# A change to a kernel

A Trainium2 kernel in Tile for eight cores. Each change is traced through the code before it is run; then its result is given, and at the end why.

## The inputs

From the reference program:

~~~python
kernel_name = 'mk_hybrid_d1_jaxref_r4_b17724'
~~~

The reference program's inputs, by name, type and shape, before any split over the cores:

~~~text
L0_attn_a_x: bfloat16 [4, 2048, 256]
L0_attn_a_Wq: bfloat16 [256, 256]
L0_attn_a_Wk: bfloat16 [256, 256]
L0_attn_a_Wv: bfloat16 [256, 256]
L0_attn_a_Wo: bfloat16 [256, 256]
L0_attn_b_Wq: bfloat16 [256, 256]
L0_attn_b_bq: bfloat16 [256]
L0_attn_b_Wk: bfloat16 [256, 256]
L0_attn_b_bk: bfloat16 [256]
L0_attn_b_Wv: bfloat16 [256, 256]
L0_attn_b_bv: bfloat16 [256]
L0_ffn_W_r: bfloat16 [256, 256]
L0_ffn_W_k: bfloat16 [256, 256]
L0_ffn_W_v: bfloat16 [256, 256]
L0_ffn_mu_r: bfloat16 [256]
L0_ffn_mu_k: bfloat16 [256]
~~~

## The kernel

This version passes the check below.

~~~python
import numpy as np
from contextlib import ExitStack
import concourse.bass as bass
import concourse.tile as tile
from concourse import mybir
from concourse.libnrt import CoreAddress
from concourse.replica_groups import get_dma_mask_from_physical, logical_to_physical_core_id
AF = mybir.ActivationFunctionType
ALU = mybir.AluOpType
AX = mybir.AxisListType
f32 = mybir.dt.float32
i32 = mybir.dt.int32
bf = mybir.dt.bfloat16
POOL = mybir.EngineType.Pool
D = 256
T = 2048
NB = 16
EPS = 1e-5
NEG = -30000.0
WARM = 384
def input_shard_spec():
    ab = ("core_a", "core_b")
    return {
        "L0_attn_a_x": (ab, None, None),
        "L0_attn_a_Wq": ("hbm", None),
        "L0_attn_a_Wk": ("hbm", None),
        "L0_attn_a_Wv": ("hbm", None),
        "L0_attn_a_Wo": (None, "hbm"),
    }
def _bf16(a):
    import ml_dtypes
    return np.asarray(a, dtype=ml_dtypes.bfloat16)
def _tables():
    pos = np.arange(T)
    rows = np.stack([np.ones(T), (pos // 8) * 8, pos % 8]).astype(np.float32)
    sel = np.zeros((8, 3, 2, 256), np.float32)
    for r in range(8):
        g = r & 1
        for i in range(8):
            slope = np.float64(2.0) ** (-8.0 * (8 * g + i + 1) / 16)
            slope = np.float64(np.float32(slope))
            parts = []
            rem = slope
            for _ in range(3):
                p = np.float64(_bf16(rem))
                parts.append(p)
                rem = rem - p
            c0 = (i // 4) * 128 + (i % 4) * 32
            for k, p in enumerate(parts):
                sel[r, 0, 0, c0 + 16 + 2 * k] = p
                sel[r, 0, 0, c0 + 17 + 2 * k] = p
                sel[r, 1, 0, c0 + 22 + 2 * k] = -1
                sel[r, 2, 0, c0 + 23 + 2 * k] = -1
                sel[r, 1, 1, c0 + 16 + 2 * k] = 1
                sel[r, 2, 1, c0 + 17 + 2 * k] = 1
                sel[r, 0, 1, c0 + 22 + 2 * k] = p
                sel[r, 0, 1, c0 + 23 + 2 * k] = p
            sel[r, 0, 1, c0 + 28] = 1
    csel = np.zeros((128, 3, 128), np.float32)
    csum = np.zeros((128, 32), np.float32)
    for j in range(4):
        for e, (c1, c2, c3) in enumerate([(-0.5, -2, 0), (-0.5, 0, 0), (-0.5, 2, 0), (0, 0, 0.125)]):
            csel[32 * j : 32 * j + 16, :, 32 * j + 28 + e] = [c1, c2, c3]
        csum[32 * j : 32 * j + 16, j] = 1
    p = np.arange(128)[:, None]
    j = np.arange(128)[None]
    diag = np.where(p > j, NEG, 0.0)
    jj = np.arange(256)[None]
    maskq = np.where((jj >= p) & (jj <= p + 128), 0.0, NEG)
    cc = np.concatenate([np.arange(64), np.arange(128, 192)])[None]
    keep = (cc >= p % 64) & (cc <= p % 64 + 128)
    tabs = np.concatenate([np.eye(128), diag, diag.T, csel.reshape(128, 384), np.where(keep, 0.0, NEG), keep, maskq, csum], axis=1)
    return rows, sel, tabs
def kernel(tc, ins, outs):
    nc = tc.nc
    with ExitStack() as es:
        const = es.enter_context(tc.sbuf_pool(name="const", bufs=1))
        _build(tc, nc, ins, outs[0], es, const)
def _build(tc, nc, ins, out, es, const):
    rows, sel, tabs = _tables()
    pid = nc.sync.partition_id()
    wk = es.enter_context(tc.sbuf_pool(name="wk", bufs=2))
    pp = es.enter_context(tc.sbuf_pool(name="pp", bufs=4))
    ps_s = es.enter_context(tc.psum_pool(name="ps_s", bufs=3))
    ps_m = es.enter_context(tc.psum_pool(name="ps_m", bufs=1))
    def mm(o, l, r, start=True, stop=True, **kw):
        return nc.tensor.matmul(o, l, r, start=start, stop=stop, skip_group_check=True, **kw)
    def ctile(shape, dt, name, tag=None):
        return const.tile(shape, dt, name=name, tag=tag or name)
    def chain(a, b):
        tc.add_manual_dep(a.ins, b.ins.name, mybir.DependencyInfo(
            mybir.DependencyClass.NoSync, mybir.DependencyReason.SCHED_ONLY), reason="concurrent row or column tiles")
    alt = [0, 0]
    fast = [0]
    keep_warm = [1]
    def misc(shape, dt, name):
        alt[1] += 1
        if alt[0] and alt[1] % 2:
            n = int(np.prod(shape[1:])) * (2 if dt == bf else 4)
            assert n <= 2048
            t = ps_s.tile([128, 4096 // (2 if dt == bf else 4)], dt, name=name + "s", tag="s")
            v = t[0 : shape[0], 0 : n // (2 if dt == bf else 4)]
            if len(shape) == 3:
                v = v.rearrange("p (a b) -> p a b", a=shape[1])
            elif len(shape) == 4:
                v = v.rearrange("p (a b c) -> p a b c", a=shape[1], b=shape[2])
            return v
        return ps_m.tile(shape, dt, name=name, tag="misc")
    V, S, G = nc.vector, nc.scalar, nc.gpsimd
    pend = []
    nxt = []
    def s_tile():
        return ps_s.tile([128, 2, 512], f32, name="s")
    def step(emit_s, emit_pv):
        first = nxt.pop() if nxt else s_tile()
        pend.append((emit_pv, emit_s(first, s_tile())))
        if len(pend) > 1:
            return drain(1)
    def run(steps):
        last = None
        for st in steps:
            last = step(*st) or last
        return last
    def heat(v):
        for j in range(4):
            mm(v[32 * j : 32 * j + 32, :], ident[:, 0:32], wsrc[:, 0 : v.shape[-1]], tile_position=(0, 32 * j))
    def warm():
        t = s_tile()
        heat(t[:, 0, 0:WARM])
        nxt.append(t)
    def drain(n=None):
        last = None
        for _ in range(len(pend) if n is None else n):
            f, st = pend.pop(0)
            last = f(st)
        return last
    x_in = ins["L0_attn_a_x"]
    xr = x_in[0].rearrange("(n p) d -> p n d", p=128)
    x_tm = ctile([128, NB, D], bf, "x_tm", "tA")
    wnat = ctile([128, 3, D], bf, "wnat")
    tabt = ctile([128, tabs.shape[1]], bf, "tabt")
    tabh = nc.inline_tensor(np.ascontiguousarray(_bf16(tabs)), name="tb_tabs")
    prow = ctile([3, T], bf, "prow", "tP")
    prh = nc.inline_tensor(_bf16(rows), name="tb_prow")
    selh = nc.inline_tensor(_bf16(sel.reshape(24, 512)), name="tb_sel")
    selt = ctile([3, 2, 256], bf, "selt")
    nc.sync.dma_start(out=x_tm[:, 0:2, :], in_=xr[:, 0:2, :])
    nc.scalar.dma_start(out=x_tm[:, 2:4, :], in_=xr[:, 2:4, :])
    nc.sync.dma_start(out=tabt[:], in_=tabh[:, :])
    for i, nm in enumerate(["Wq", "Wk", "Wv"]):
        [nc.sync, nc.scalar, nc.sync][i].dma_start(out=wnat[:, i, :], in_=ins["L0_attn_a_" + nm][:, :])
    nc.scalar.dma_start(out=prow[:], in_=prh[:, :])
    nc.sync.dma_start(out=selt[:].rearrange("a b c -> a (b c)"), in_=selh[bass.ds(pid * 3, 3), :])
    for i in range(1, 4):
        nc.scalar.dma_start(out=x_tm[:, 4 * i : 4 * i + 4, :], in_=xr[:, 4 * i : 4 * i + 4, :])
    ident = tabt[:, 0:128]
    mneg = tabt[:, 128:256]
    mnegT = tabt[:, 256:384]
    cselt = [tabt[:, 384 + 128 * i : 512 + 128 * i] for i in range(3)]
    maskt = tabt[:, 768:896].rearrange("p (c e) -> p c e", e=64)
    keept = tabt[:, 896:1024].rearrange("p (c e) -> p c e", e=64)
    maskq = tabt[:, 1024:1280]
    csum = tabt[:, 1280:1312]
    wsrc = ctile([128, 512], bf, "wsrc")
    V.memset(wsrc[:], 0.0)
    def rsqrt(var, n, y, tag):
        v = wk.tile([128, 8], f32, name="ve" + tag)
        u = wk.tile([128, 8], f32, name="u" + tag)
        h = wk.tile([128, 8], i32, name="h" + tag)
        v, u, h = v[:, 0:n], u[:, 0:n], h[:, 0:n]
        V.tensor_scalar(v, var, EPS, None, ALU.add)
        V.tensor_scalar(h, v.bitcast(i32), 1, None, ALU.arith_shift_right)
        V.tensor_scalar(y.bitcast(i32), h, -1.0, float(0x5F3759DF), ALU.mult, ALU.add)
        for _ in range(2):
            V.tensor_tensor(u, v, y, ALU.mult)
            V.scalar_tensor_tensor(u, u, -0.5, y, ALU.mult, ALU.mult)
            V.scalar_tensor_tensor(y, u, 1.5, y, ALU.add, ALU.mult)
    def stats(src, mv, tag):
        st = wk.tile([128, 6], f32, name="st" + tag, bufs=4)
        V.bn_stats(st[:], src)
        V.bn_aggr(mv, st[:])
    def ln_blocks(src, n, dst, tag):
        mv = wk.tile([128, 8, 2], f32, name="mv" + tag)
        rs = wk.tile([128, 8], f32, name="rs" + tag)
        for i in range(n):
            stats(src(i), mv[:, i, :], tag)
        rsqrt(mv[:, 0:n, 1], n, rs[:, 0:n], tag)
        for i in range(n):
            V.tensor_scalar(dst(i), src(i), mv[:, i, 0:1], rs[:, i : i + 1], ALU.subtract, ALU.mult)
    wTp = ctile([128, 2, 2, 256], bf, "wTp")
    wvT = ctile([128, 2, 128], bf, "wvT")
    V.memset(wTp[:], 0.0)
    for c in range(2):
        pt = misc([128, 3, 128], bf, "ptw")
        for i in range(3):
            nc.tensor.transpose(pt[:, i, :], wnat[:, i, c * 128 : (c + 1) * 128], ident)
        dq = wTp[:, c, 0, :].rearrange("p (h e) -> p h e", e=32)[:, :, 0:16]
        dk = wTp[:, c, 1, :].rearrange("p (h e) -> p h e", e=32)[:, :, 0:16]
        S.mul(dq, pt[:, 0, :].rearrange("p (h e) -> p h e", e=16), 0.25)
        S.copy(dk, pt[:, 1, :].rearrange("p (h e) -> p h e", e=16))
        S.copy(wvT[:, c, :], pt[:, 2, :])
    wod = ctile([128, 2, 128], bf, "wod")
    woT = ctile([128, D], bf, "woT")
    nc.scalar.dma_start(out=wod[:], in_=ins["L0_attn_a_Wo"][:, :].rearrange("(a p) d -> p a d", p=128))
    xnT = ctile([128, 2, T], bf, "xnT", "tX")
    QTb = ctile([128, 2, T], bf, "QTb", "tQ")
    QTa = ctile([128, 2, T], bf, "QTa", "tU")
    KTa = ctile([128, 2, T], bf, "KTa", "tW")
    Vaug = ctile([128, NB, 8, 32], bf, "Vaug", "tY")
    mpad = ctile([128, 2, 128], bf, "mpad")
    krun = ctile([1, 2, 4], f32, "krun")
    flags = ctile([1, 8], i32, "flags")
    V.memset(krun[:], 0.0)
    yl = [ctile([128, 2, 7, D], bf, "yl0"), ctile([128, 2, 4, D], bf, "yl1")]
    xl = [ctile([128, 7, D], bf, "xl0"), ctile([128, 4, D], bf, "xl1")]
    gath = tc.dram_tile([4, T, D], bf, name="gath")
    G.memset(mpad[:], 0.0)
    G.memset(Vaug[:, :, :, 16:32], 1.0)
    cc = es.enter_context(
        tc.collective(replica_groups=[list(range(8))], shared_outs=[yl[0][:], yl[1][:], gath[:, :, :]], sems=5))
    sem_y = cc.sems[0:2]
    sem_g = cc.sems[2:5]
    def send(arm, target, dst, src, sem):
        base = arm.logical - arm.logical % 8
        ph = logical_to_physical_core_id(base + target)
        pa = CoreAddress.from_physical(ph)
        mask = get_dma_mask_from_physical(arm.pa.phys, ph)
        cc.remote_dma(dst, src, remote_sem=sem, pid=pa.pnc, routing_id=pa.rid, dma_engine_mask=mask)
    def increments(arm, sender, target):
        base = arm.logical - arm.logical % 8
        a = logical_to_physical_core_id(base + sender)
        b = logical_to_physical_core_id(base + target)
        return bin(get_dma_mask_from_physical(a, b)).count("1")
    def true_max(b, gr):
        w = 128 * (b + 1)
        bs = slice(128 * b, 128 * b + 128)
        col = mpad[:, gr, :].rearrange("p (h e) -> p h e", e=32)[:, :, 28:29]
        for k0 in range(0, w, 512):
            kw = min(512, w - k0)
            ts = [s_tile(), s_tile()]
            for j in range(4):
                r = slice(32 * j, 32 * j + 32)
                mm(ts[j // 2][:, j % 2, 0:kw], QTb[r, gr, bs], KTa[r, gr, k0 : k0 + kw], tile_position=(32 * j, 0))
            for pr in range(2):
                if k0 + kw == w:
                    V.tensor_tensor(ts[pr][:, :, kw - 128 : kw], ts[pr][:, :, kw - 128 : kw],
                                    mnegT.unsqueeze(1).to_broadcast([128, 2, 128]), ALU.add)
                cp = col[:, 2 * pr : 2 * pr + 2, :]
                if k0 == 0:
                    V.tensor_reduce(cp, ts[pr][:, :, 0:kw], AX.X, ALU.max, negate=True)
                else:
                    m2 = wk.tile([128, 2, 1], bf, name="m2")
                    V.tensor_reduce(m2[:], ts[pr][:, :, 0:kw], AX.X, ALU.max, negate=True)
                    V.tensor_tensor(cp, cp, m2[:], ALU.min)
        pc = misc([128, 128], f32, "pcm")
        mm(pc[:], mpad[:, gr, :], ident)
        V.tensor_tensor(QTa[:, gr, bs], pc[:], QTb[:, gr, bs], ALU.add)
    def proj(t):
        sl = slice(512 * t, 512 * t + 512)
        xn = wk.tile([128, 4, D], bf, name="xn")
        ln_blocks(lambda i: x_tm[:, 4 * t + i, :], 4, lambda i: xn[:, i, :], "a")
        for c in range(2):
            pt = misc([128, 512], bf, "ptx")
            for i in range(4):
                nc.tensor.transpose(pt[:, i * 128 : (i + 1) * 128], xn[:, i, c * 128 : (c + 1) * 128], ident)
            (S.copy if t < 2 else V.tensor_copy)(xnT[:, c, sl], pt[:])
            yield
        for gr in range(2):
            gs = slice(128 * gr, 128 * gr + 128)
            pq = misc([128, 512], f32, "pq")
            for c in range(2):
                mm(pq[:], wTp[:, c, 0, gs], xnT[:, c, sl], start=c == 0, stop=False)
            mm(pq[:], selt[:, 0, gs], prow[:, sl], start=False)
            S.copy(QTb[:, gr, sl], pq[:])
            yield
            pk = misc([128, 512], f32, "pk")
            for c in range(2):
                mm(pk[:], wTp[:, c, 1, gs], xnT[:, c, sl], start=c == 0, stop=False)
            mm(pk[:], selt[:, 1, gs], prow[:, sl], start=False)
            S.copy(KTa[:, gr, sl], pk[:])
            yield
    def prep_wo():
        for gr in range(2):
            wop = misc([128, D], bf, "wop")
            nc.tensor.transpose(wop[:, 0:128], wod[:, gr, :], ident)
            V.tensor_copy(woT[:, 128 * gr : 128 * gr + 128], wop[:, 0:128])
            yield
    def proj_v(t):
        pv = misc([128, 4, 128], f32, "pv")
        for i in range(4):
            b = 4 * t + i
            for c in range(2):
                mm(pv[:, i, :], xnT[:, c, b * 128 : (b + 1) * 128], wvT[:, c, :], start=c == 0, stop=c == 1)
        S.copy(Vaug[:, 4 * t : 4 * t + 4, :, 0:16], pv[:].rearrange("p b (h e) -> p b h e", e=16))
        yield
    def stat_a(t):
        sl = slice(512 * t, 512 * t + 512)
        mx = wk.tile([128, 2], bf, name="mx")
        for gr in range(2):
            Ps = wk.tile([128, 3, 512], bf, name="P123")
            V.tensor_tensor(Ps[:, 2, :], KTa[:, gr, sl], KTa[:, gr, sl], ALU.mult)
            if t > 0:
                V.tensor_tensor(Ps[:, 1, :], QTb[:, gr, sl], QTb[:, gr, sl], ALU.mult)
                V.tensor_tensor(Ps[:, 0, :], QTb[:, gr, sl], KTa[:, gr, sl], ALU.mult)
            pc = misc([128, 512], f32, "pc")
            lst = [2] if t == 0 else [0, 1, 2]
            for i in lst:
                mm(pc[:], cselt[i], Ps[:, i, :], start=i == lst[0], stop=i == 2)
            if t > 0:
                V.tensor_tensor(QTa[:, gr, sl], pc[:], QTb[:, gr, sl], ALU.add)
            V.tensor_reduce(mx[:, gr : gr + 1], pc[:], AX.X, ALU.max)
            yield
        prw = misc([1, 2, 128], f32, "prw")
        for gr in range(2):
            mm(prw[:, gr, :], mx[:, gr : gr + 1], ident)
        def heads(e):
            return prw[:].rearrange("p g (j e) -> p g j e", e=32)[:, :, :, e]
        V.tensor_tensor(krun[:], krun[:], heads(31), ALU.max)
        if t > 0:
            fa = wk.tile([1, 2, 4], f32, name="fa")
            V.tensor_tensor(fa[:], krun[:], heads(29), ALU.add)
            V.scalar_tensor_tensor(fa[:], fa[:], 68.0 / 74.0, heads(30), ALU.mult, ALU.max)
            fm = wk.tile([1, 1], f32, name="fm")
            V.tensor_reduce(fm[:], fa[:].rearrange("p a b -> p (a b)"), AX.X, ALU.max)
            V.tensor_scalar(flags[:, t - 1 : t], fm[:], 68.0, None, ALU.is_gt)
        yield
    def seq(*gens):
        for g in gens:
            yield from g
    def pull(g, n=1000, until=None):
        for _ in range(n):
            v = next(g, "end")
            if isinstance(v, tuple) or v == "end" or (until and v == until):
                return v
    def drive(steps, g, per=1):
        for st in steps:
            run([st])
            pull(g, per)
    ENG = [mybir.EngineType.PE, mybir.EngineType.DVE]
    def guard_a(t):
        unsafe = nc.values_load(flags[0:1, t - 1 : t], engines=ENG, min_val=0, max_val=1)
        with tc.If(unsafe == 1):
            for gr in range(2):
                for b in range(4 * t, 4 * t + 4):
                    true_max(b, gr)
    atms = {}
    def attn_steps(t):
        atm = wk.tile([128, 4, 128], bf, name="atm")
        atms[t] = atm
        out_ = []
        for gr in range(2):
            accs = []
            for kb in range(4 * t + 4):
                out_.append(a_step(atm, accs, t, gr, kb))
        return out_
    ytms = {}
    def out_proj(t, atm):
        pt = ps_s.tile([128, 8, 128], bf, name="pat", tag="s")
        for b in range(4):
            nc.tensor.transpose(pt[:, b, :], atm[:, b, :], ident)
        aT = wk.tile([128, 4, 128], bf, name="aT")
        V.tensor_copy(aT[:], pt[:, 0:4, :])
        py = ps_s.tile([128, 4, D], f32, name="py", tag="s")
        for b in range(4):
            mm(py[:, b, :], aT[:, b, :], woT[:])
        ytm = wk.tile([128, 4, D], bf, name="ytm")
        ytms[t] = ytm
        V.tensor_copy(ytm[:, 0:2, :], py[:, 0:2, :])
        V.tensor_copy(ytm[:, 2:4, :], py[:, 2:4, :])
    def a_step(atm, accs, qt, gr, kb):
        off = max(0, kb - 4 * qt) * 128
        w = 512 - off
        q0 = qt * 512 + off
        def emit_s(*ts):
            m = None
            for j in (2, 3, 0, 1):
                r = slice(32 * j, 32 * j + 32)
                m0, m = m, mm(ts[j // 2][:, j % 2, 0:w], KTa[r, gr, kb * 128 : (kb + 1) * 128], QTa[r, gr, q0 : q0 + w],
                              tile_position=(32 * j, 0))
                if m0 is not None:
                    chain(m, m0)
            if kb >= 4 * qt:
                for j in range(4):
                    m0, m = m, mm(ts[j // 2][:, j % 2, 0:128], ident, mneg, start=False)
                    chain(m, m0)
            Ps = []
            for pr in range(2):
                P = pp.tile([128, 2, 512], bf, name="P")
                S.activation(P[:, :, 0:w], ts[pr][:, :, 0:w], AF.Exp)
                Ps.append(P)
            return Ps
        def emit_pv(Ps):
            if not accs:
                accs.append(ps_m.tile([128, 512], f32, name="acc", tag="acc"))
            acc = accs[0]
            last = None
            for j in (2, 3, 0, 1):
                m0, last = last, mm(acc[32 * j : 32 * j + 32, off:512], Vaug[:, kb, gr * 4 + j, :], Ps[j // 2][:, j % 2, 0:w],
                          start=kb == 0, stop=kb == 4 * qt + 3, tile_position=(0, 32 * j))
                if m0 is not None:
                    chain(last, m0)
            if kb == 4 * qt + 3:
                with tc.high_priority():
                    ot = wk.tile([128, 512], bf, name="ot")
                    V.tensor_copy(ot[:], acc[:])
                    pt = ps_m.tile([128, 4, 4, 32], bf, name="pto", tag="acc")
                    for b in range(4):
                        nc.tensor.transpose(pt[:, b, :, :], ot[:, b * 128 : (b + 1) * 128], ident)
                    rc = wk.tile([128, 4, 4, 1], f32, name="rc")
                    V.reciprocal(rc[:], pt[:, :, :, 16:17])
                    V.tensor_tensor(
                        atm[:, :, gr * 64 : gr * 64 + 64].rearrange("p b (h e) -> p b h e", e=16),
                        pt[:, :, :, 0:16], rc[:].to_broadcast([128, 4, 4, 16]), ALU.mult)
                    if gr == 1:
                        out_proj(qt, atm)
            elif kb < 4 * qt and keep_warm[0]:
                warm()
            return last
        return emit_s, emit_pv
    def exchange(ts_, wait_seg=None):
        for arm in tc.SwitchCoreId([POOL], n=128):
            r = arm.logical % 8
            g = r & 1
            for t in ts_:
                for tg in range(2):
                    for si, (f, n) in enumerate([(5 * tg, 7), (10 + 2 * tg, 4)]):
                        b0, b1 = max(4 * t, f), min(4 * t + 4, f + n)
                        if b0 < b1:
                            send(arm, r - g + tg, yl[si][:, g, b0 - f : b1 - f, :], ytms[t][:, b0 - 4 * t : b1 - 4 * t, :],
                                 sem_y[0 if t < 3 else 1])
            if wait_seg is not None:
                tot = 0
                for tt in (range(3) if wait_seg == 0 else [3]):
                    for f, n in [(5 * g, 7), (10 + 2 * g, 4)]:
                        if max(4 * tt, f) < min(4 * tt + 4, f + n):
                            tot += increments(arm, r - g, r) + increments(arm, r - g + 1, r)
                cc.wait_inc(sem_y[wait_seg], tot, acquire=[yl[0][:], yl[1][:]] if wait_seg == 0 else [yl[1][:]])
    W = {}
    def prep_weights():
        def load_w(name, eng):
            t = wk.tile([128, 2, D], bf, name="wld", tag="wld", bufs=4)
            eng.dma_start(out=t[:], in_=ins[name][:, :].rearrange("(a p) d -> p a d", p=128))
            return t
        def wT(t, dst_copy):
            for c in range(2):
                pt = misc([128, D], bf, "ptw2")
                for a in range(2):
                    nc.tensor.transpose(pt[:, a * 128 : (a + 1) * 128], t[:, a, c * 128 : (c + 1) * 128], ident)
                dst_copy(c, pt)
                yield
        mu = ctile([128, 2, 2], bf, "mu")
        for i, nm in enumerate(["mu_r", "mu_k"]):
            nc.sync.dma_start(out=mu[:, i, :], in_=ins["L0_ffn_" + nm][:].rearrange("(c p) -> p c", p=128))
        muf = ctile([128, 2, 2, 2], f32, "muf")
        V.tensor_copy(muf[:, :, :, 0], mu[:])
        V.tensor_scalar(muf[:, :, :, 1], mu[:], -1.0, 1.0, ALU.mult, ALU.add)
        for nm, sh in [("wr", [128, 2, 2, D]), ("wk", [128, 2, 2, D]), ("wvf", [128, 2, D]),
                       ("wb", [128, 2, 2, 512]), ("wbv", [128, 2, D]), ("brow", [1, 2, D]), ("bpad", [1, 2, 512]),
                       ("ones", [1, 128]), ("bvb", [128, D])]:
            W[nm] = ctile(sh, bf, "W" + nm)
        W["bcol"] = ctile([128, 2, 4], f32, "Wbcol")
        def scaled(dst, i):
            def f(c, pt):
                for s in range(2):
                    V.tensor_scalar(dst[:, c, s, :], pt[:], muf[:, i, c, s : s + 1], None, ALU.mult)
            return f
        yield from wT(load_w("L0_ffn_W_r", nc.sync), scaled(W["wr"], 0))
        yield from wT(load_w("L0_ffn_W_k", nc.sync), scaled(W["wk"], 1))
        yield from wT(load_w("L0_ffn_W_v", nc.sync), lambda c, pt: V.tensor_scalar(W["wvf"][:, c, :], pt[:], 0.5, None, ALU.mult))
        G.memset(W["wb"][:], 0.0)
        for i, nm in enumerate(["L0_attn_b_Wq", "L0_attn_b_Wk"]):
            t = load_w(nm, nc.sync)
            for c in range(2):
                d = W["wb"][:, i, c, :].rearrange("p (h e) -> p h e", e=32)[:, :, 0:16]
                V.tensor_scalar(d, t[:, c, :].rearrange("p (h e) -> p h e", e=16), 0.25 if i == 0 else 1.0, None, ALU.mult)
        nc.sync.dma_start(out=W["wbv"][:], in_=ins["L0_attn_b_Wv"][:, :].rearrange("(a p) d -> p a d", p=128))
        nc.sync.dma_start(out=W["bvb"][:], in_=ins["L0_attn_b_bv"][:].unsqueeze(0).to_broadcast([128, D]))
        for i, nm in enumerate(["bq", "bk"]):
            nc.sync.dma_start(out=W["brow"][:, i, :], in_=ins["L0_attn_b_" + nm][:].unsqueeze(0))
        bp = W["bpad"]
        G.memset(bp[:], 0.0)
        G.memset(W["ones"][:], 1.0)
        for i in range(2):
            V.tensor_scalar(bp[:, i, :].rearrange("p (h e) -> p h e", e=32)[:, :, 0:16],
                            W["brow"][:, i, :].rearrange("p (h e) -> p h e", e=16), 0.25 if i == 0 else 1.0, None, ALU.mult)
        G.memset(bp[:, 1, :].rearrange("p (h e) -> p h e", e=32)[:, :, 16:17], 1.0)
        pb = misc([128, 8], f32, "pb")
        for i in range(2):
            for hg in range(4):
                mm(pb[:, 4 * i + hg : 4 * i + hg + 1], bp[:, i, hg * 128 : hg * 128 + 128], W["ones"][:, 0:1])
        V.tensor_copy(W["bcol"][:].rearrange("p a b -> p (a b)"), pb[:])
        yield
    def load_xl():
        gs = pid % 2
        xf = x_in[0]
        nc.sync.dma_start(out=xl[0][:], in_=xf[bass.ds(gs * 640, 896), :].rearrange("(n p) d -> p n d", p=128))
        nc.sync.dma_start(out=xl[1][:], in_=xf[bass.ds(gs * 256 + 1280, 512), :].rearrange("(n p) d -> p n d", p=128))
    o_tm = {}
    sqp = ctile([128, 2], bf, "sqp")
    def guard_c(si, c_max):
        pfl = misc([1, 128], f32, "pfl")
        mm(pfl[:], sqp[:, si : si + 1], ident)
        fmc = wk.tile([1, 1], f32, name="fmc")
        V.tensor_reduce(fmc[:], pfl[:], AX.X, ALU.max)
        V.tensor_scalar(flags[:, 4 + si : 5 + si], fmc[:], 60.0 * 60.0, None, ALU.is_gt)
        unsafe = nc.values_load(flags[0:1, 4 + si : 5 + si], engines=ENG, min_val=0, max_val=1)
        with tc.If(unsafe == 1):
            c_max()
    def segment(si, nb, nq, o0, W):
        m = 7 if si == 0 else 4
        sx = str(si)
        x1 = ctile([128, m, D], bf, "x1" + sx, "tA" if si == 0 else "x1" + sx)
        n1 = ctile([128, m, D], bf, "n1" + sx)
        nT = ctile([128, 2, 1 + 128 * m], bf, "nT" + sx)
        kact = ctile([128, 2, 128 * m], bf, "kact" + sx, "tP" if si == 0 else "kact1")
        x2 = ctile([128, m, D], bf, "x2" + sx)
        ob = ctile([128, m, D], bf, "o_tm" + sx)
        o_tm[si] = ob
        if si == 0:
            Qb = ctile([128, 4, 896], bf, "Qb", "tQ")
            Kb = ctile([128, 4, 896], bf, "Kb")
            VL = ctile([128, 7, 16, 32], bf, "VL")
            VU = ctile([128, 7, 16, 32], bf, "VU")
            otb = ctile([128, 4, 768], bf, "otb")
        else:
            halves = []
            for tg in ["tU", "tW", "tY"]:
                t = ctile([128, 4096], bf, "seg1" + tg, tg)
                halves += [t[:, 0:2048], t[:, 2048:4096]]
            Qb, Kb, otb = [h.rearrange("p (a b) -> p a b", a=4) for h in (halves[0], halves[1], halves[5])]
            VL, VU = [h.rearrange("p (a b c) -> p a b c", a=4, b=16) for h in halves[2:4]]
        def pairs(n, f=0):
            return [(b, min(2, n - b)) for b in range(f, n, 2)]
        for ap, val in [(nT[:, :, 0:1], 0.0), (VL[0:64, 0:nb, :, 16:32], 1.0), (VU[64:128, 0:nb, :, 16:32], 1.0),
                        (VL[64:128, 0:nb, :, :], 0.0), (VU[0:64, 0:nb, :, :], 0.0)]:
            tc.keep_in_program_order(G.memset(ap, val))
        mvs = ctile([128, 3, m, 2], f32, "mvs" + sx)
        rss = ctile([128, 3, m], f32, "rss" + sx)
        def evac(dst, src):
            (S.copy if fast[0] else V.tensor_copy)(dst, src)
        def norm_T(k, src, b, n):
            for i in range(b, b + n):
                V.tensor_scalar(n1[:, i, :], src[:, i, :], mvs[:, k, i, 0:1], rss[:, k, i : i + 1], ALU.subtract, ALU.mult)
            pt = misc([128, 2, 256], bf, "ptn")
            for i in range(n):
                for c in range(2):
                    nc.tensor.transpose(pt[:, c, i * 128 : (i + 1) * 128], n1[:, b + i, c * 128 : (c + 1) * 128], ident)
            evac(nT[:, :, 1 + b * 128 : 1 + (b + n) * 128], pt[:, :, 0 : n * 128])
        def groups(n, f=0):
            ps = pairs(n, f)
            return [ps[0:2], ps[2:]] if len(ps) > 2 else [ps]
        def rs_group(k, g):
            f, l = g[0][0], g[-1][0] + g[-1][1]
            rsqrt(mvs[:, k, f:l, 1], l - f, rss[:, k, f:l], "g")
        def ffn_k(b, n):
            t0 = b * 128
            w = n * 128
            pk = misc([128, 2, 256], f32, "pkf")
            for o in range(2):
                k = 0
                for c in range(2):
                    for s in range(2):
                        mm(pk[:, o, 0:w], W["wk"][:, c, s, o * 128 : (o + 1) * 128], nT[:, c, 1 + t0 - s : 1 + t0 - s + w],
                           start=k == 0, stop=k == 3)
                        k += 1
            kr = wk.tile([128, 2, 256], bf, name="kr")
            if fast[0]:
                S.activation(kr[:, :, 0:w], pk[:, :, 0:w], AF.Relu)
            else:
                V.tensor_scalar(kr[:, :, 0:w], pk[:, :, 0:w], 0.0, None, ALU.max)
            V.tensor_tensor(kact[:, :, t0 : t0 + w], kr[:, :, 0:w], kr[:, :, 0:w], ALU.mult)
        def ffn_r(b, n):
            pr = misc([128, 2, D], f32, "prf")
            for i in range(n):
                k = 0
                for c in range(2):
                    for s in range(2):
                        c0 = 1 + (b + i) * 128 - s
                        mm(pr[:, i, :], nT[:, c, c0 : c0 + 128], W["wr"][:, c, s, :], start=k == 0, stop=k == 3)
                        k += 1
            sg = wk.tile([128, 2, D], bf, name="sg", bufs=4)
            with tc.high_priority():
                S.activation(sg[:, 0:n, :], pr[:, 0:n, :], AF.Tanh, scale=0.5)
            return sg
        def ffn_v(b, n, sg, src, dst):
            pv = misc([128, 2, D], f32, "pvf")
            for i in range(n):
                for c in range(2):
                    mm(pv[:, i, :], kact[:, c, (b + i) * 128 : (b + i + 1) * 128], W["wvf"][:, c, :], start=c == 0, stop=c == 1)
            u = wk.tile([128, 2, D], bf, name="uf")
            V.scalar_tensor_tensor(u[:, 0:n, :], sg[:, 0:n, :], 1.0, pv[:, 0:n, :], ALU.add, ALU.mult)
            V.tensor_tensor(dst, u[:, 0:n, :], src[:, b : b + n, :], ALU.add)
        gs_ = groups(nb)
        for g in gs_:
            for b, n in g:
                V.tensor_tensor(x1[:, b : b + n, :], yl[si][:, 0, b : b + n, :], yl[si][:, 1, b : b + n, :], ALU.add)
                V.tensor_tensor(x1[:, b : b + n, :], x1[:, b : b + n, :], xl[si][:, b : b + n, :], ALU.add)
                for i in range(b, b + n):
                    stats(x1[:, i, :], mvs[:, 0, i, :], "g")
                yield None
            rs_group(0, g)
        for g in gs_:
            for b, n in g:
                norm_T(0, x1, b, n)
                yield None
            sgs = []
            for b, n in g:
                ffn_k(b, n)
                yield None
                sgs.append(ffn_r(b, n))
                yield None
            for (b, n), sg in zip(g, sgs):
                ffn_v(b, n, sg, x1, x2[:, b : b + n, :])
                for i in range(b, b + n):
                    stats(x2[:, i, :], mvs[:, 1, i, :], "g")
                yield None
            rs_group(1, g)
        yield "proj"
        np_ = len(pairs(nb))
        sqm = ctile([128, 2, np_], f32, "sqm" + sx)
        for g in gs_:
            for b, n in g:
                norm_T(1, x2, b, n)
                yield None
            for b, n in g:
                w = n * 128
                t0 = 1 + b * 128
                for i, dstt in enumerate([Qb, Kb]):
                    if alt[0] and fast[0]:
                        parts = [(0, 4, ps_s.tile([128, 4, 256], f32, name="pqb", tag="s"))]
                    else:
                        parts = [(0, 2, misc([128, 2, 256], f32, "pqb")), (2, 4, misc([128, 2, 256], f32, "pqb"))]
                    for h0, h1, pq in parts:
                        for hg in range(h0, h1):
                            for c in range(2):
                                mm(pq[:, hg - h0, 0:w], W["wb"][:, i, c, hg * 128 : (hg + 1) * 128], nT[:, c, t0 : t0 + w],
                                   start=c == 0, stop=c == 1)
                        if i == 0 and fast[0]:
                            for hg in range(h0, h1):
                                S.activation(dstt[:, hg, b * 128 : b * 128 + w], pq[:, hg - h0, 0:w], AF.Identity,
                                             bias=W["bcol"][:, i, hg : hg + 1])
                        else:
                            V.tensor_tensor(dstt[:, h0:h1, b * 128 : b * 128 + w], pq[:, :, 0:w],
                                            W["bcol"][:, i, h0:h1].unsqueeze(2).to_broadcast([128, h1 - h0, w]), ALU.add)
                        yield None
                psq = misc([128, 2, 256], f32, "psq")
                for i, dstt in enumerate([Qb, Kb]):
                    sq = wk.tile([128, 4, 256], bf, name="sq")
                    V.tensor_tensor(sq[:, :, 0:w], dstt[:, :, b * 128 : b * 128 + w], dstt[:, :, b * 128 : b * 128 + w], ALU.mult)
                    for hg in range(4):
                        mm(psq[32 * hg : 32 * hg + 32, i, 0:w], csum, sq[:, hg, 0:w], tile_position=(0, 32 * hg))
                V.tensor_reduce(sqm[:, :, b // 2], psq[:, :, 0:w], AX.X, ALU.max)
                yield None
                pv = misc([128, 2, D], f32, "pvb")
                for i in range(n):
                    for c in range(2):
                        mm(pv[:, i, :], nT[:, c, t0 + i * 128 : t0 + (i + 1) * 128], W["wbv"][:, c, :], start=c == 0, stop=c == 1)
                pvr = pv[:, 0:n, :].rearrange("p b (h e) -> p b h e", e=16)
                for dst, r in ((VL, slice(0, 64)), (VU, slice(64, 128))):
                    V.tensor_tensor(dst[r, b : b + n, :, 0:16], pvr[r],
                                    W["bvb"][r].rearrange("p (h e) -> p h e", e=16).unsqueeze(1).to_broadcast([64, n, 16, 16]),
                                    ALU.add)
                yield None
        yield "guard"
        def norms():
            sqr = wk.tile([128, 2], f32, name="sqr")
            V.tensor_reduce(sqr[:], sqm[:], AX.X, ALU.max)
            V.tensor_tensor(sqp[:, si : si + 1], sqr[:, 0:1], sqr[:, 1:2], ALU.mult)
            yield None
        def c_true_max():
            for lb in range(nq):
                k0, k1 = max(lb * 128 - 64, 0), min(lb * 128 + 192, 128 * nb)
                f = k0 - (lb * 128 - 64)
                for hg in range(4):
                    ts = [s_tile(), s_tile()]
                    mp = wk.tile([128, 128], bf, name="mpc")
                    V.memset(mp[:], 0.0)
                    for j in range(4):
                        r = slice(32 * j, 32 * j + 32)
                        mm(ts[j // 2][:, j % 2, 0 : k1 - k0], Qb[r, hg, lb * 128 : lb * 128 + 128], Kb[r, hg, k0:k1],
                           tile_position=(32 * j, 0))
                    for pr in range(2):
                        V.tensor_tensor(ts[pr][:, :, 0 : k1 - k0], ts[pr][:, :, 0 : k1 - k0],
                                        maskq[:, f : f + k1 - k0].unsqueeze(1).to_broadcast([128, 2, k1 - k0]), ALU.add)
                        V.tensor_reduce(mp[:].rearrange("p (h e) -> p h e", e=32)[:, 2 * pr : 2 * pr + 2, 16:17],
                                        ts[pr][:, :, 0 : k1 - k0], AX.X, ALU.max, negate=True)
                    pc = ps_m.tile([128, 128], f32, name="pcc", tag="misc")
                    mm(pc[:], mp[:], ident)
                    V.tensor_tensor(Qb[:, hg, lb * 128 : lb * 128 + 128], pc[:], Qb[:, hg, lb * 128 : lb * 128 + 128], ALU.add)
        x3 = ctile([128, m, D], bf, "x3" + sx, "tA" if si == 0 else "x1" + sx)
        def c_step(accs, a0, a1, hg, b, n, premask):
            w = n * 192
            def emit_s(*ts):
                so = [ts[j // 2][:, j % 2, 0:w].rearrange("p (i c) -> p i c", c=192) for j in range(4)]
                ms = []
                if premask:
                    for j in range(4):
                        ms.append(mm(so[j].rearrange("p i (c e) -> p i c e", e=64)[:, :, 0::2, :], ident,
                                     maskt.unsqueeze(1).to_broadcast([128, n, 2, 64])))
                for kb in range(b, b + n):
                    for h in range(2):
                        k0 = 128 * kb + 64 * h
                        parts = [(0, 192, k0, k0 - 64)]
                        if h == 0 and kb == a0:
                            parts = [(64, 192, k0, k0), (0, 64, 128 * (a1 if a1 < nb else a0), 128 * a1 - 64)]
                        if h == 1 and kb == a1 - 1:
                            parts = [(0, 128, k0, k0 - 64), (128, 192, 128 * max(a0, 1) - 64, 128 * a0)]
                        for x, (c0, c1, kk, qq) in enumerate(parts):
                            for j in range(4):
                                r = slice(32 * j, 32 * j + 32)
                                ms.append(mm(so[j][64 * h : 64 * h + 64, kb - b, c0:c1], Kb[r, hg, kk : kk + 64],
                                             Qb[r, hg, qq : qq + c1 - c0], start=not premask and kb == b and x == 0,
                                             tile_position=(32 * j, 64 * h)))
                for m0, m1 in zip(ms, ms[1:]):
                    chain(m1, m0)
                Ps = []
                for pr in range(2):
                    P = pp.tile([128, 2, 512], bf, name="P")
                    Pf = P[:].rearrange("p a b -> p (a b)")[:, 0 : 2 * w]
                    S.activation(Pf.rearrange("p (a b) -> p a b", a=2), ts[pr][:, :, 0:w], AF.Exp)
                    if not premask:
                        Pm = Pf.rearrange("p (a c e) -> p a c e", c=3, e=64)[:, :, 0::2, :]
                        V.tensor_tensor(Pm, Pm, keept.unsqueeze(1).to_broadcast([128, 2 * n, 2, 64]), ALU.mult)
                    Ps.append(Pf.rearrange("p (a i c) -> p a i c", a=2, c=192))
                return Ps
            def emit_pv(Ps):
                if not accs:
                    accs.append(ps_m.tile([128, 512], f32, name="acc", tag="acc"))
                acc = accs[0]
                ms = []
                for kb in range(b, b + n):
                    first, end = kb == a0, kb == a1 - 1
                    q0 = (kb - a0) * 128
                    mms = [(VL, kb, 64 if first else 0, 192, q0 if first else q0 - 64),
                           (VU, kb, 0, 128 if end else 192, q0)]
                    if first and a1 < nb:
                        mms.append((VL, a1, 0, 64, 128 * (a1 - a0) - 64))
                    if end and a0 > 0:
                        mms.append((VU, a0 - 1, 128, 192, 0))
                    for x, (vt, vb, c0, c1, qs) in enumerate(mms):
                        for j in range(4):
                            ms.append(mm(acc[32 * j : 32 * j + 32, qs : qs + c1 - c0], vt[:, vb, hg * 4 + j, :],
                                         Ps[j // 2][:, j % 2, kb - b, c0:c1], start=first and x == 0, tile_position=(0, 32 * j)))
                for m0, m1 in zip(ms, ms[1:]):
                    chain(m1, m0)
                last = ms[-1]
                if b + n == a1:
                    (S.copy if hg % 2 else V.tensor_copy)(otb[:, hg, a0 * 128 : a1 * 128], acc[:, 0 : (a1 - a0) * 128])
                    if hg == 3:
                        for l in range(a0, a1):
                            c_out(l)
                return last
            return emit_s, emit_pv
        def c_out(lb):
            pt = misc([128, 4, 4, 32], bf, "ptc")
            for hg in range(4):
                nc.tensor.transpose(pt[:, hg, :, :], otb[:, hg, lb * 128 : (lb + 1) * 128], ident)
            rc = wk.tile([128, 4, 4, 1], f32, name="rcb")
            V.reciprocal(rc[:], pt[:, :, :, 16:17])
            y = wk.tile([128, 4, 4, 16], bf, name="yb")
            V.tensor_tensor(y[:], pt[:, :, :, 0:16], rc[:].to_broadcast([128, 4, 4, 16]), ALU.mult)
            V.tensor_tensor(x3[:, lb, :], y[:].rearrange("p a b c -> p (a b c)"), x2[:, lb, :], ALU.add)
            stats(x3[:, lb, :], mvs[:, 2, lb, :], "g")
        def c_steps(premask):
            out_ = []
            for a0 in range(0, nq, 4 if si == 0 else 2):
                a1 = min(a0 + (4 if si == 0 else 2), nq)
                for hg in range(4):
                    accs = []
                    for b in range(a0, a1, 2):
                        out_.append(c_step(accs, a0, a1, hg, b, min(2, a1 - b), premask))
            return out_
        yield c_steps, c_true_max, norms
        for g in groups(nq) if si == 0 else [[p] for p in pairs(nq)]:
            rs_group(2, g)
            for b, n in g:
                norm_T(2, x3, b, n)
                yield None
            sgs = []
            for b, n in g:
                f = max(b, o0)
                ffn_k(f, b + n - f)
                yield None
                sgs.append(ffn_r(f, b + n - f))
                yield None
            for (b, n), sg in zip(g, sgs):
                f = max(b, o0)
                ffn_v(f, b + n - f, sg, x3, ob[:, f : b + n, :])
                yield None
    def gather(part):
        si = min(part, 2) // 2
        for arm in tc.SwitchCoreId([POOL], n=128):
            r = arm.logical % 8
            g = r & 1
            l0, l1 = [[(0, 4), (1, 4)], [(4, 6), (4, 6)], [(1, 3), (1, 4)]][part][g]
            f = [5 * g, 10 + 2 * g][si]
            send(arm, 0, gath[r // 2, (f + l0) * 128 : (f + l1) * 128, :].rearrange("(n p) d -> p n d", p=128),
                 o_tm[si][:, l0:l1, :], sem_g[part])
            if r == 0:
                cc.wait_inc(sem_g[part], sum(increments(arm, s, 0) for s in range(8)), acquire=[gath[:, :, :]])
                for lo, hi in [[(0, 4), (6, 9)], [(4, 6), (9, 11)], [(11, 16)]][part]:
                    nc.gpsimd.dma_start(out=out[:, lo * 128 : hi * 128, :], in_=gath[:, lo * 128 : hi * 128, :])
    for _ in range(14):
        t = s_tile()
        mm(t[:, 0, :], wsrc[:, 0:128], wsrc[:])
    def exact(gr):
        for b in range(4):
            true_max(b, gr)
            yield
    alt[0] = 1
    pull(proj(0))
    pull(proj(1))
    pull(stat_a(0))
    pull(stat_a(1))
    pull(proj_v(0))
    pull(proj_v(1))
    guard_a(1)
    alt[0] = 0
    st = attn_steps(1)
    run(st[:1])
    g = seq(exact(0), exact(1), prep_wo(), proj(2), proj_v(2), stat_a(2))
    drive(st[1:], g)
    st = attn_steps(0)
    run(st[:1])
    exchange([1])
    drive(st[1:-1], g)
    pull(g)
    guard_a(2)
    run(st[-1:])
    st = attn_steps(2)
    run(st[:1])
    exchange([0])
    load_xl()
    g = seq(proj(3), proj_v(3), stat_a(3), prep_weights())
    drive(st[1:-1], g)
    pull(g)
    keep_warm[0] = 1
    guard_a(3)
    run(st[-1:])
    st = attn_steps(3)
    run(st[:1])
    exchange([2], wait_seg=0)
    g0 = segment(0, 7, 6, 0, W)
    keep_warm[0] = 0
    alt[0] = 1
    pull(g0, 5)
    run(st[1:7])
    nm = None
    for k, a in enumerate(st[7:-1]):
        run([a])
        for _ in range(2):
            if nm is None:
                if pull(g0, 1, until="guard") == "guard":
                    c0, c0_max, norms0 = pull(g0)
                    nm = norms0()
            else:
                pull(nm, 1)
    if nm is None:
        pull(g0, until="guard")
        c0, c0_max, norms0 = pull(g0)
        nm = norms0()
    pull(nm)
    run(st[-1:])
    drain()
    exchange([3], wait_seg=1)
    guard_c(0, c0_max)
    fast[0] = 1
    g1 = segment(1, 4, 4, 1, W)
    steps = c0(True)
    run(steps[:3])
    pull(g1, 2)
    nm = None
    for k, c in enumerate(steps[3:-1]):
        run([c])
        for _ in range(4):
            if nm is None:
                if pull(g1, 1, until="guard") == "guard":
                    c1, c1_max, norms1 = pull(g1)
                    nm = norms1()
    if nm is None:
        pull(g1, until="guard")
        c1, c1_max, norms1 = pull(g1)
        nm = norms1()
    pull(nm)
    guard_c(1, c1_max)
    run(steps[-1:])
    c1 = c1(True)
    run(c1[:1])
    pull(g0, 3)
    for i, c in enumerate(c1[1:]):
        run([c])
        pull(g0, 2)
        if i == 4:
            gather(0)
        if i == 5:
            pull(g1, 1)
    drain()
    pull(g0)
    gather(1)
    pull(g1)
    gather(2)
~~~

## The check

Each version is built for the chip and then run in the instruction-level simulator with its race detector on. The run must end, and the outputs must be finite and agree with the reference within bounds. A version can fail by a data race, a semaphore race, a deadlock, NaN or inf, wrong values, a read of memory that it has not written, or a refusal by the build. The simulator fills memory that was never written with NaN and refuses most reads of bytes that still belong to an earlier tile. Tile gives a tile its slot at its first write; tiles of one tag take their slots in the order in which the code first writes them, while other ready work may be reordered; a deadlock over slots is found when the kernel is built.

## Change 1, to the kernel above

~~~diff
--- before.py
+++ after.py
@@ -17,7 +17,7 @@
 NB = 16
 EPS = 1e-5
 NEG = -30000.0
-WARM = 384
+WARM = 512
 def input_shard_spec():
     ab = ("core_a", "core_b")
     return {
@@ -413,7 +413,7 @@
                         pt[:, :, :, 0:16], rc[:].to_broadcast([128, 4, 4, 16]), ALU.mult)
                     if gr == 1:
                         out_proj(qt, atm)
-            elif kb < 4 * qt and keep_warm[0]:
+            if (kb < 4 * qt and keep_warm[0]) or (keep_warm[0] == 2 and (kb < 4 * qt + 3 or gr == 0)):
                 warm()
             return last
         return emit_s, emit_pv
@@ -816,6 +816,7 @@
     pull(proj_v(1))
     guard_a(1)
     alt[0] = 0
+    keep_warm[0] = 2
     st = attn_steps(1)
     run(st[:1])
     g = seq(exact(0), exact(1), prep_wo(), proj(2), proj_v(2), stat_a(2))
@@ -827,6 +828,7 @@
     pull(g)
     guard_a(2)
     run(st[-1:])
+    keep_warm[0] = 1
     st = attn_steps(2)
     run(st[:1])
     exchange([0])
~~~

### Trace

1. The hunks.
   - `WARM` goes from 384 to 512. It sets the width of the `heat` matmuls into `t[:, 0, 0:WARM]`, which lie in the first bank of an "s" tile.
   - In `emit_pv`, the `elif` becomes an `if` with a second clause for `keep_warm[0] == 2`. This gives more `warm()` calls, so more "s" tiles pass through `nxt`.
   - `keep_warm[0] = 2` is set before `attn_steps(1)`.
   - `keep_warm[0] = 1` is set after the last step of `attn_steps(0)` has been run.

2. Width. Can 512 columns overrun something? An "s" tile is `[128, 2, 512]` f32, so `t[:, 0, 0:512]` is 2048 bytes, one bank exactly. `wsrc` is `[128, 512]` bf16 and `V.memset(wsrc[:], 0.0)` fills all of it before any warm. The Trainium skill's PSUM page allows one matmul up to 512 fp32 columns in one bank. The four `heat` matmuls go to quadrants 32j at `(0, 32*j)`, so the column tiles have disjoint partitions. The width is legal.

3. Count in `nxt`. Could two warm tiles pile up and one be lost or hold a slot? `step` pops `nxt`, takes a second `s_tile()`, emits the scores, then drains one `emit_pv`. Each `emit_pv` reaches `warm()` at most once, because it now has one `if` after the end block.
   - First trip, t=1: step 0 drains nothing. Step 1 drains kb=0 and warms one tile. Step 2 pops it.
   - Middle: step 8 (gr 1, kb 0) drains gr 0, kb=7. The end block runs, then `gr == 0` permits `warm()`, and step 9 pops that tile.
   - Last: the step after gr 1, kb=7 drains it. Here `kb < 7` and `gr == 0` are both false, so there is no warm.
   The list never holds more than one tile.

4. Slots around `exact`. `drive` runs a step, then one `true_max`, which takes `ts = [s_tile(), s_tile()]` while a warm tile W is held. With `bufs=3` that is W plus two. The pair waits for the step's tiles, whose readers are the two `S.activation` calls already emitted. For b<4 the width is at most 512, so there is one k0 trip. The next step then pops W and takes a slot that the `V.tensor_reduce` calls freed. No cycle forms.

5. `out_proj` takes `pat` and `py` from the same tag under `tc.high_priority()`. Is W held then? It runs on the drain of gr 1, kb=4qt+3, after that step popped W as `first`. For t=1 this is step 0 of t=0: live tiles are first, second and `pat`. `py` can take the slot of `pat`: its matmuls read `aT`, and the copy that makes `aT` is `pat`'s last reader. No warm follows, so nothing extra is held.

6. `guard_a(2)` is the new situation. Running st[-2] of t=0 drains gr 1, kb=1; `1 < 3` now warms, so W is live across the `tc.If`. Inside, `true_max` for b=8..11 has w=1152..1536, three k0 trips, each with a pair. Do two slots suffice? Each pair is written by four matmuls and ends with its reduces inside the same trip; no third "s" tile is written before these. `pcm` uses `ps_m`, since `alt[0] = 0`. The st[-2] tiles were read by exps before the If. W's heat precedes the If and its next accessor follows it, so no release inside the block depends on W. The pending `acc` and P tiles are not requested inside. The suspected deadlock does not occur.

7. After the guard, `run(st[-1:])` pops W and drains kb=2, gr 1, which warms W2 under value 2. Then the value is 1; step 0 of t=2 pops W2 and drains kb=3, gr 1: `3 < 0` is false, so there is no warm. Later steps follow the old rule, and `guard_a(3)` sees no W: the drain before it is kb=9, not below 8.

8. Values. Could heat zeros or bits leak into scores? In W the j=0 matmul uses `start=True`, clearing the bank's bits over all four quadrants, and overwrites 0:w. The diagonal masks with `start=False` add on columns 0:128, where w is at least 128 and the bits are set. `S.activation` reads only `0:w`, so columns from w to 512 are never read. Heat and score writes to that bank are both on PE. The skill states that MATMULs start and complete in program order. Concerning row tiles, heat spans all rows including j=0's row group, while j=2, 3 and 1 use other banks.

9. Forecast: no fault was found. The riskiest new access is the warm tile held over `guard_a(2)`; it closes on `bufs=3` for "s" with `ts = [s_tile(), s_tile()]` freed by each trip's reduces. A builder restriction on tiles live across an If is the remaining doubt, though `acc` already is one. The version should pass.

Verdict before the run: it passes the check (chance of passing: 89 in 100).

### Result

The version deadlocked.

~~~text
concourse.bass_interp.DeadlockException: Deadlock detected!
Tile s_1600 (needed by I-1599, BassTileConditionalBlock from kernel.py::342) is waiting for a slot of tag 's' (without tag= or offset=, a tile's tag is its name) of pool 'ps_s' (bufs=3); only 1 of that tag's slots is held (by s_1583), but this control-flow block can't start until as many are free as its body uses.
If the tiles on a line above must be live at the same time, raise bufs= for their tag or give some of them another tag.
Core 0, ins I-1897, InstMatmult from kernel.py::87 deadlocked waiting for instruction I-1883, InstMatmult from kernel.py::87 to start in instruction I-1897
Core 0, ins I-1898, InstMatmult from kernel.py::87 deadlocked waiting for instruction I-1883, InstMatmult from kernel.py::87 to start in instruction I-1898
Core 0, ins I-1903, InstMatmult from kernel.py::87 deadlocked waiting for instruction I-1883, InstMatmult from concourse/kernels/
~~~

## Trying a fix

The message says that `BassTileConditionalBlock` I-1599, needing s_1600, cannot start until as many "s" slots of `ps_s` are free as its body uses; one is held, by s_1583. By the code that is the `tc.If` of `guard_a(2)`. Running st[-2] of t=0 drains gr 1, kb=1, where the new clause with `keep_warm[0] == 2` calls `warm()`. The tile stays in `nxt` over the block and is popped only by `run(st[-1:])` behind it. The body's `true_max` pairs cycle through likely all three slots, so block and holder wait for each other. Trace step 6 counted live pairs, not this entry condition. The I-1897 and I-1898 lines only follow from it; the last line is cut. This repair leaves `nxt` empty at the guard. Suppressing that one drain's warm keeps every other. The other guards already meet an empty `nxt`.

~~~diff
--- before.py
+++ after.py
@@ -825,7 +825,10 @@
     run(st[:1])
     exchange([1])
-    drive(st[1:-1], g)
+    drive(st[1:-2], g)
+    keep_warm[0] = 1
+    drive(st[-2:-1], g)
     pull(g)
     guard_a(2)
+    keep_warm[0] = 2
     run(st[-1:])
     keep_warm[0] = 1
~~~

With value 1 the drain of gr 1, kb=1 at qt=0 fails both clauses, so no warm tile spans `guard_a(2)`. The scores emitted before it are read by exps that precede the block, as in the passing kernel. Value 2 returns for kb=2, whose tile the first step of t=2 pops, with no block between. The remaining risk is a second fault hidden behind this one, such as a warm tile beside the `exact` pairs in t=1, which need exactly the other two slots. Chance of passing: 90 in 100.

The patched version passed the check.

The run confirms that with `nxt` empty at `guard_a(2)` the version builds and passes; it was not run on a chip. The patch cures the fault. It gives up one warm tile, that of gr 1, kb=1 in t=0, and keeps the width of 512 and the other added warms. No run tested the return to value 2 alone. That I-1897 and I-1898 "only follow from it" is a reading that fits the pass. No other printed guard needs mending.

## Why change 1 failed

The deciding rule comes from the message: a control-flow block starts only when as many slots of a tag are free as its body uses. A slot whose last reader is ordered behind the block cannot become free first. The message counts one of the three slots as held, and the block still waits with the other two free, so its body needs all three. Before the change, `kb < 4 * qt` was `1 < 0` at the drain before `guard_a(2)`, and that kept every warm tile away from the guard.

On a chip. The build stops while the instructions are being ordered, so no program exists and nothing reaches a chip.

The trace in hindsight. Step 6 found the place and traced it correctly up to the warm tile, then closed it with "no release inside the block depends on W". It never asked what the block needs before it may start. Its conclusion "The suspected deadlock does not occur" is false, and so is the claim in step 9 that the held warm tile "closes on `bufs=3`". The signs in the code were an "s" tile in `nxt` at `with tc.If(unsafe == 1)` and a body that takes 48 tiles of the same three-slot tag.

Step 9 then calmed the remaining doubt with "`acc` already is one". That comparison fails: the guarded body takes only tags "s" and "misc" from PSUM, so a live `acc` takes no slot from it.

Step 7 had the telling contrast: it noted that `guard_a(3)` sees no warm tile, since the drain before it is kb=9, not below 8. It did not conclude that an empty `nxt` might be a condition at `guard_a(2)` too, which the patched version restores.

To carry over. When a change lets a tile stay live across a `tc.If`, compare the slots left free in its tag with what the whole body uses, since by the message the block starts only when that many are free. A live tile of a tag that the body does not use is no precedent.
